# A change to a kernel

A Trainium2 kernel in raw Bass. Each change is traced through the code before it is run; then its result is given, and at the end why.

## The inputs

From the reference program:

~~~python
kernel_name = 'mk_recurrent_d1_jaxref_r2_1e5ea2'
~~~

The reference program's inputs, by name, type and shape:

~~~text
L0_attn_x: float32 [16, 1024, 512]
L0_attn_W_el: float32 [512, 24]
L0_attn_b_el: float32 [24]
L0_attn_W_le: float32 [24, 512]
L0_attn_b_le: float32 [512]
L0_ffn_router_w: float32 [8, 512]
L0_ffn_expert_weights: float32 [8, 512, 512]
~~~

## The kernel

This version passes the check below. Parts that the changes do not touch are left out, as marked.

~~~python
import math
from contextlib import ExitStack
import numpy as np
import concourse.bass as bass
from concourse import mybir
F32 = mybir.dt.float32
F16 = mybir.dt.float16
I32 = mybir.dt.int32
BF16 = mybir.dt.bfloat16
ALU = mybir.AluOpType
ACT = mybir.ActivationFunctionType
AXX = mybir.AxisListType.X
RMAX = bass.bass_isa.ReduceOp.max
P = 128
HALVES = 2
GOLAY_N, GOLAY_R = 24, 12
# ... lines 17 to 21 left out
GT = 4
U = 4
BLOCKS = (2, 4, 8, 16, 32)
def fourier_constants(E):
    H = E // 2
# ... lines 27 to 37 left out
    C = E // P
# ... lines 39 to 47 left out
    for head in (0, *range(NE - 1, 1, -1)):
        path += [(head, b) for b in range(1, NE if head == 0 else head)]
    return path
def routing_constants(NE, cap, TB):
    path = pair_path(NE)
    head, partner = np.asarray(path).T
# ... lines 54 to 62 left out
    same = np.concatenate([ramp, key, head, partner, region, carry, np.arange(P)])
    return np.concatenate([np.broadcast_to(same, (P, same.size)), lane, P * lane, own, not_before], axis=1)
def build(nc, x_in, W_el, b_el, W_le, b_le, router_w, experts, consts, out):
    B, S, E = x_in.shape
    NE = experts.shape[0]
    N = B * S
    T = N // P
    C = E // P
    H = E // 2
    CH = H // P
    Q = H // 2
    TB = U * GT
    R = T // TB
    assert R == NE and Q == P
    NL = NE + GOLAY_N
# ... lines 78 to 80 left out
    NX = NQ
    NT = NX + T
    assert NX % U == 0 and T % U == 0 and T == P
    XR = NX // U
# ... lines 85 to 90 stand in the diff
    info_dram = nc.dram_tensor("token_info", (N, INFO_W), F32, kind="Internal").ap()
    info_tiles = info_dram.rearrange("(t p) w -> p t w", p=P)
    pair_tokens = nc.dram_tensor("pair_tokens", (TROWS, P), I32, kind="Internal").ap()
    pair_slots = pair_tokens.rearrange("r (c o) -> (r c) o", o=1)
    extra_dram = nc.dram_tensor("extra_sums", (NX, P, E), F32, kind="Internal").ap()
    ctx = ExitStack()
    with ctx:
        def sb(name, shape, dt=F32):
            return ctx.enter_context(nc.sbuf_tensor(name, shape, dt))
        def sem(name):
            return ctx.enter_context(nc.semaphore(name))
        w_hi = sb("w_hi", [P, NE, C, E], F16)
        w_lo = sb("w_lo", [P, NE, C, E], F16)
        arena = sb("arena", [P, 12288])
        xbuf = sb("xbuf", [P, U, GT, E])
        xT4 = sb("xT4", [P, 2, C, GT * P])
        CW = NE + 4 * NQ + NQ * TB + P + 2 + NQ + P
        cst = sb("cst", [P, C * H + 2 * C + len(BLOCKS) + CW])
        cq_hi = sb("cq_hi", [P, 2, Q], F16)
        cq_lo = sb("cq_lo", [P, 2, Q], F16)
        c_hi = sb("c_hi", [P, CH, H], F16)
        c_lo = sb("c_lo", [P, CH, H], F16)
        wle3 = sb("wle3", [96, E], BF16)
        ident = sb("ident", [P, P])
        ident_b = sb("ident_b", [P, P], BF16)
        ident_h = sb("ident_h", [P, P], F16)
        wcat = sb("wcat", [P, C, P])
        avg = sb("avg", [P, P])
        norm2 = sb("norm2", [P, NE])
# ... lines 120 to 123 left out
        bel = sb("bel", [P, GOLAY_N])
# ... lines 125 to 141 left out
        tok = sb("tok", [P, 2, TB], I32)
# ... lines 143 to 163 left out
        psum = ctx.enter_context(nc.psum_tensor("banks", [P, 8, 512], F32))
# ... lines 165 to 172 left out
        key_c, first_c, second_c, region_c = (cst[:, o + NQ * i:o + NQ * (i + 1)] for i in range(4))
        o += 4 * NQ
        carry_c = cst[:, o:o + NQ * TB]
        o += NQ * TB
        iota_c = cst[:, o:o + P]
        o += P
        lane_c, base_c, own_c = cst[:, o:o + 1], cst[:, o + 1:o + 2], cst[:, o + 2:o + 2 + NQ]
        o += 2 + NQ
        nbefore_c = cst[:, o:o + P]
        diff = arena[:, 0:NE * CH * E].rearrange("p (s c e) -> p s c e", s=NE, c=CH)
        raw = arena[:, NE * CH * E:NE * CH * E + LH * C * E].rearrange("p (s c e) -> p s c e", s=LH, c=C)
        quart = w_lo[:, :, :, :].rearrange("p s c e -> p (s c e)").bitcast(F32).rearrange("p (s c e) -> p s c e", s=NE, c=CH)
        scr = w_hi[:, :, :, :].rearrange("p s c e -> p (s c e)").bitcast(F32)
        x01 = scr[:, 0:1024]
        junk = scr[:, 1024:2048]
        tabf = scr[:, 2048:3072].rearrange("p (c h) -> p c h", c=C)
        cf = scr[:, 3072:4096].rearrange("p (s k h) -> p s k h", s=2, k=CH)
        welraw = scr[:, 4096:4096 + C * GOLAY_N].rearrange("p (c n) -> p c n", c=C)
        welpm = scr[:, 4224:4224 + C * GOLAY_N].rearrange("p (c n) -> p c n", c=C)
        msb = scr[:, 4352:4352 + C * GOLAY_N].rearrange("p (c n) -> p c n", c=C)
        rtr = scr[0:NE, 4608:4608 + E]
        wle = scr[0:96, 5120:5120 + E]
        wlpm = scr[0:96, 5632:5632 + E]
        wlh = scr[0:96, 6144:6144 + E // 2].bitcast(BF16)
# ... lines 197 to 202 stand in the diff
        (m1, m2, mx1, mx2, zs, d2, e2, p1, p2, den, w1, w2, nlow, nhigh, fix, kmax, kmin,
         slotf) = (rsm[:, i] for i in range(18))
        oh12, ux12 = rsc[:, 2:4], rsc[:, 6:8]
        p12, w12 = (rsm[:, i:i + 2] for i in (7, 10))
        tokTf = latT[:, 0, 0:2 * P].rearrange("p (h t) -> p h t", h=2)
        to_tile = latT[:, 1, 0:2 * NT].rearrange("p (h t) -> p h t", h=2)
        onehot = xT4[:, :, :, :].rearrange("p b c n -> p (b c n)")[:, 0:T * 2 * NE].rearrange(
# ... lines 210 to 217 left out
        yp2 = raw2[:, :, H:E]
# ... lines 219 to 235 left out
            at += m
        v["st"] = v["st"].rearrange("p (r k) -> p r k", r=2)
        v["mv"] = v["mv"].rearrange("p (r k) -> p r k", r=2)
        def sems(names):
# ... lines 240 to 245 stand in the diff
        far_stored = sem("far_stored")
        c_mm, c_copied, c_lo_ready, m_mm, wel_ready, m_copied, rt_mm, wcat_raw, wmean_mm, wcat_ready, wle_ready = sems(
            "c_mm c_copied c_lo_ready m_mm wel_ready m_copied rt_mm wcat_raw wmean_mm wcat_ready wle_ready")
        norm_ready, norm_red, norm_root, wsc_ready, wpm_ready, whi_ready, wsum_ready, wlo_ready = sems(
            "norm_ready norm_red norm_root wsc_ready wpm_ready whi_ready wsum_ready wlo_ready")
        sort_init, iota_ready = sems("sort_init iota_ready")
        t1_done, t1_copied, mm1_done, latT_copied, back_done, lat_copied = sems(
            "t1_done t1_copied mm1_done latT_copied back_done lat_copied")
        stats_ready, aggr_ready, var_ready, sd_ready, newton, rstd_ready = sems(
# ... lines 255 to 264 stand in the diff
        ld_x2 = [sem(f"ld_x2_{i}") for i in range(U)]
        ld_e = [sem(f"ld_e{i}") for i in range(U)]
        stored = [sem(f"stored{i}") for i in range(2)]
        extra_stored = [sem(f"extra_stored{i}") for i in range(2)]
        inf_init, gidx_ready, sidx_ready, raw_ready, uv_ready, hi_ready, split_ready = sems(
            "inf_init gidx_ready sidx_ready raw_ready uv_ready hi_ready split_ready")
        coef_mul, coef_sum, coef_ready, x_done, x_scaled, acc_init, acc_ready = sems("coef_mul coef_sum coef_ready x_done x_scaled acc_init acc_ready")
        turned = [sem(f"turned{i}") for i in range(2)]
        uvT_done, hl_ready = sems("uvT_done hl_ready")
        split_seen, bits_seen, y_seen, sum_seen = sems("split_seen bits_seen y_seen sum_seen")
        bits_in, pad_ready, e_done, t_ready, z_ready, g_ready, y_done, y_copied, s_ready, sg_ready, o_ready = sems(
            "bits_in pad_ready e_done t_ready z_ready g_ready y_done y_copied s_ready sg_ready o_ready")
        yp_ready = sem("yp_ready")
        TURN = (0, 1, 3, 5)
        block = ctx.enter_context(nc.Block())
        def after(eng, s, v):
            if isinstance(v, int) and v <= 0:
                return
            eng.wait_ge(s, v)
        def rounds(eng, count, step, head=1):
            for i in range(head):
                for k in range(U):
                    step(i, k)
            with eng.Fori(head, count - 1) as i:
                for k in range(U):
# ... lines 290 to 295 stand in the diff
            with eng.Fori(XR + 1, MR - 1) as i:
                for k in range(U):
                    step(i, k)
            for k in range(U):
                step(MR - 1, k, last=True)
        def first_main(i):
            return isinstance(i, int) and i == XR
        def extra(i):
            return isinstance(i, int) and i < XR
# ... lines 305 to 308 left out
        def parts_free(eng, i, k):
            if extra(i) or (first_main(i) and k < 2):
                after(eng, uvT_done, i * U + k - 3)
            else:
                eng.wait_ge(turned[k % 2], turns_before(i, k))
        def at(i, k, ahead):
            return i + (k + ahead) // U, (k + ahead) % U
        def later_than_first(i):
# ... lines 317 to 331 stand in the diff
                sp.dma_start(xbuf[:, k], x_tiles[:, bass.ds((i * U + k) * GT, GT), :]).then_inc(ld_x[k], 16)
            def load_expert(e):
# ... lines 334 to 355 stand in the diff
                m, b = (i - XR) * U + k, k % 2
                sp.wait_ge(split_ready, i * U + k + 1)
                sp.sem_inc(split_seen, 1)
                sp.wait_ge(bits_in, m + 1)
                sp.sem_inc(bits_seen, 1)
                if first_main(i) and k < 2:
                    sp.wait_ge(x_done, NX - 4 + k + 1)
                else:
                    sp.wait_ge(y_done, m - 1)
                sp.sem_inc(y_seen, 1)
                sp.dma_start_transpose(facing[b], parts[b]).then_inc(turned[b], 16)
            def extra_sum(i, k):
                m = (i - XR) * U + k
                if not first_main(i):
                    sp.wait_ge(t_ready, m - U + 1)
                    sp.sem_inc(sum_seen, 1)
                which = sp.value_load(tile_exp[0:1, 2, bass.ds(m, 1)], min_val=0, max_val=NX - 1)
                sp.dma_start(ebuf[:, k], extra_dram[bass.ds(which, 1)].rearrange("o p e -> p (o e)")).then_inc(ld_e[k], 16)
# ... lines 374 to 377 left out
            for n in range(NX):
                if NX <= n + 3 < NX + 2:
                    turn_main(*at(n // U, n % U, 3))
                sp.wait_ge(acc_ready, n + 1)
                sp.dma_start(extra_dram[n], acc2[:, n % 2]).then_inc(extra_stored[n % 2], 16)
            sp.wait_ge(tiles_ready, 3)
            for b in range(2):
                sp.wait_ge(extra_stored[b], 16 * (NX // 2))
# ... lines 386 to 389 left out
        def _(pool):
            G = nc.gpsimd
            n = [0]
            def link(ins):
                n[0] += 1
                ins.then_inc(pch, 1)
                pool.wait_ge(pch, n[0])
            G.memset(wle, 0.0).then_inc(zeroed, 1)
            G.memset(wcat[:, :, :], 0.0).then_inc(zeroed, 1)
            G.memset(avg[:, :], 1.0 / E)
            G.memset(ones[:, :], 1.0).then_inc(ones_ready, 1)
            link(G.memset(ident[:, :], 0.0))
            G.affine_select(out=ident[:, :], in_=ident[:, :], compare_op=ALU.not_equal, fill=1.0, base=0,
                            pattern=[[-1, P]], channel_multiplier=1).then_inc(ident_ready, 1)
            pool.wait_ge(ident_ready, 1)
            G.tensor_copy(ident_b[:, :], ident[:, :])
            G.tensor_copy(ident_h[:, :], ident[:, :]).then_inc(ident_ready, 1)
            G.iota(tok[:, 1, :], pattern=[[P, TB]], base=-P * TB, channel_multiplier=1).then_inc(iota_ready, 1)
            link(G.memset(info[:, :, :], 0.0))
            G.memset(info_bits[:, :, :, GOLAY_N:GOLAY_N + 1], 1.0).then_inc(info_init, 1)
            def halves(e):
                w = raw[:, e % LH]
                pool.wait_ge(ld_w[e % LH], 16 * (e // LH + 1))
                G.tensor_tensor(diff[:, e], w[:, 0:CH], w[:, CH:C], ALU.subtract).then_inc(wdiff_ready, 1)
                pool.wait_ge(wdiff_ready, e + 1)
                pool.wait_ge(norm_ready, e + 1)
                G.tensor_tensor(w[:, 0:CH], w[:, 0:CH], w[:, CH:C], ALU.add).then_inc(wadd_ready, 1)
# ... lines 417 to 439 stand in the diff
                                        in_offset=bass.IndirectOffsetOnAxis(ap=trow[:, h:h + 1], axis=1)).then_inc(rows_loaded, 16)
            pool.wait_ge(info_stored, 16 * R)
            def gather(k):
                tokens = bass.IndirectOffsetOnAxis(ap=gidx[:, k:k + 1], axis=0)
                pool.indirect_dma_start(out=x2[:, k], out_offset=None, in_=x_rows, in_offset=tokens,
                                        bounds_check=N - 1, oob_is_err=False).then_inc(ld_x2[k], 16)
                pool.indirect_dma_start(out=inf2[:, k], out_offset=None, in_=info_dram, in_offset=tokens,
                                        bounds_check=N - 1, oob_is_err=False).then_inc(ld_x2[k], 16)
            def scatter_out(k):
                pool.indirect_dma_start(out=out_rows, out_offset=bass.IndirectOffsetOnAxis(ap=sidx[:, k:k + 1], axis=0),
                                        in_=o2[:, k % 2], in_offset=None,
                                        bounds_check=N - 1, oob_is_err=False).then_inc(stored[k % 2], 16)
            def extra_coef(n):
                k = n % U
                pool.wait_ge(ld_x2[k], 32 * (n // U + 1))
                after(pool, x_scaled, n - U + 1)
# ... lines 456 to 495 left out
            main_coef(XR, 1)
            main_rounds(pool, step)
            for b in range(2):
# ... lines 499 to 521 stand in the diff
                last.then_inc(c_copied, 1)
            act.wait_ge(m_mm, 1)
# ... lines 524 to 545 stand in the diff
                after(act, back_done, g - 1)
                nc.scalar.activation(latT[:, k % 2], psum[:, 2], ACT.Copy).then_inc(latT_copied, 1)
            def exps(n):
                act.wait_ge(dx_ready, n + 1)
                nc.scalar.activation(ex, dl, ACT.Exp)
                nc.scalar.activation(e2, d2, ACT.Exp).then_inc(exp_ready, 1)
            def bits_copy(n):
                act.wait_ge(corr_ready, n + 1)
                after(act, info_stored, 16 * n)
                for c in range(3):
                    last = nc.scalar.activation(info_bits[:, :, c, 0:GOLAY_N], bits.rearrange("p n t -> p t n"), ACT.Copy)
                last.then_inc(bits_copied, 1)
            def info_store(n):
# ... lines 559 to 578 stand in the diff
                if later and k == 1:
                    exps(i - 1)
                    bits_copy(i - 1)
                if k == 2:
                    act.wait_ge(var_ready, i + 1)
                    nc.scalar.activation(rt1[:, 1], rt1[:, 0], ACT.Sqrt).then_inc(sd_ready, 1)
# ... lines 585 to 596 stand in the diff
            bits_copy(R - 1)
            high(NE - 2, wscale[:, NE - 2])
            high(NE - 1, wscale[:, NE - 1])
            info_store(R - 1)
            def bits_part(i, k):
# ... lines 602 to 604 left out
                nc.scalar.activation(bits2[b], inf2[:, k, 16:64].bitcast(BF16), ACT.Copy).then_inc(bits_in, 1)
            def gather_index(i, k):
                nc.scalar.activation(gidx[:, k:k + 1], tile_tok[:, bass.ds(i * U + k, 1)], ACT.Copy).then_inc(gidx_ready, 1)
            def high_part(i, k):
# ... lines 609 to 611 left out
                nc.scalar.activation(hi4[ring(i, k)], uv2[:, b], ACT.Copy, scale=inf2[:, k, 1:2]).then_inc(hi_ready, 1)
            def turned_copy(n):
                act.wait_ge(uvT_done, n + 1)
                after(act, x_done, n - 3)
                nc.scalar.activation(hl4[n % 4], psum[:, n % 2].bitcast(F16).rearrange("p (v c n) -> p v c n", v=2, c=C),
                                     ACT.Copy).then_inc(hl_ready, 1)
            def extra_step(n):
# ... lines 619 to 630 left out
                nc.scalar.activation(t2[:, b], psum[:, 4 + k], ACT.Copy, scale=cab[:, k, 0:1]).then_inc(x_scaled, 1)
            def step(i, k, last=False):
# ... lines 633 to 638 left out
                nc.scalar.activation(ysb2[:, b, Q:E], psum[:, 2 + b, Q:E], ACT.Copy, scale=1.0 / (XS * CS)).then_inc(y_copied, 1)
# ... lines 640 to 647 left out
                nc.scalar.activation(sidx[:, k:k + 1], tile_tok[:, bass.ds(i * U + k, 1)], ACT.Copy).then_inc(sidx_ready, 1)
# ... lines 649 to 662 left out
        def _(dve):
            n = [0]
            def link(ins):
                n[0] += 1
                ins.then_inc(dch, 1)
                dve.wait_ge(dch, n[0])
# ... lines 669 to 678 left out
            dve.wait_ge(ld_x01, 16)
# ... lines 680 to 706 left out
            dve.wait_ge(ld_cst, 16)
# ... lines 708 to 727 left out
            for c in range(C):
                last = V.tensor_scalar(tabf[:, c], tab[:, c], v["q1"][:, c:c + 1], 2.0 * CS, ALU.mult, ALU.mult)
            last.then_inc(filt_ready, 1)
            dve.wait_ge(ld_small, 16 * 8)
            V.tensor_tensor(welpm[:, 0:CH], welraw[:, 0:CH], welraw[:, CH:C], ALU.add)
            V.tensor_tensor(welpm[:, CH:C], welraw[:, 0:CH], welraw[:, CH:C], ALU.subtract).then_inc(wel_ready, 1)
            V.tensor_scalar(bel[:, :], bel[:, :], -1.0, None, ALU.mult)
            V.tensor_tensor(wlr[:, 0:H], wle[:, 0:H], wle[:, H:E], ALU.add)
            link(V.tensor_tensor(wlpm[:, H:E], wle[:, 0:H], wle[:, H:E], ALU.subtract))
            V.tensor_tensor(wlpm[:, 0:Q], wlr[:, 0:Q], wlr[:, Q:H], ALU.add)
            link(V.tensor_tensor(wlpm[:, Q:H], wlr[:, 0:Q], wlr[:, Q:H], ALU.subtract))
            link(V.tensor_scalar(wlpm[:, 0:H], wlpm[:, 0:H], 0.5, None, ALU.mult))
            half = XS * CS / 2
            link(V.tensor_scalar(wlh, wlpm, half, None, ALU.mult))
            link(V.scalar_tensor_tensor(wlr, wlpm, half, wlh, ALU.mult, ALU.subtract))
# ... lines 743 to 745 left out
            V.tensor_tensor(wle3[64:96], wlr[64:96], wlm[64:96], ALU.subtract).then_inc(wle_ready, 1)
            dve.wait_ge(c_copied, 1)
            V.tensor_tensor(cqf[:, 0], cf[:, 0, 0, 0:Q], cf[:, 0, 0, Q:H], ALU.add)
            link(V.tensor_tensor(cqf[:, 1], cf[:, 0, 0, 0:Q], cf[:, 0, 0, Q:H], ALU.subtract))
# ... lines 750 to 756 stand in the diff
            dve.wait_ge(iota_ready, 1)
            link(V.tensor_copy(tokf[:, :], tok[:, 1, :]))
            dve.wait_ge(m_copied, 2)
            dve.wait_ge(zeroed, 2)
            V.tensor_tensor(wcat[:, 0:CH, NE:NL], msb[:, 0:CH], msb[:, CH:C], ALU.add)
            V.tensor_tensor(wcat[:, CH:C, NE:NL], msb[:, 0:CH], msb[:, CH:C], ALU.subtract).then_inc(wcat_raw, 1)
            dve.wait_ge(wmean_mm, 1)
            V.tensor_tensor(wcat[:, :, 0:NL], wcat[:, :, 0:NL], psum[:, 4, 0:NL].unsqueeze(1).broadcast_to([P, C, NL]),
                            ALU.subtract).then_inc(wcat_ready, 1)
# ... lines 766 to 775 left out
            def low_sums(e, scale):
                lo, hi = (t[:, bass.ds(e, 1), 0:CH].rearrange("p o c n -> p (o c) n") for t in (w_lo, w_hi))
                dve.wait_ge(whi_ready, e + 1)
                V.scalar_tensor_tensor(lo, quart[:, bass.ds(e, 1)].rearrange("p o c n -> p (o c) n"), scale[:, 1:2], hi, ALU.mult,
                                       ALU.subtract).then_inc(wsum_ready, 1)
            def low_differences(e):
                V.scalar_tensor_tensor(w_lo[:, e, CH:C], diff[:, e], wscale[:, e, 0:1], w_hi[:, e, CH:C], ALU.mult,
                                       ALU.subtract).then_inc(wlo_ready, 1)
            def stat(i, k, q):
                if q == 0:
                    dve.wait_ge(ld_x[k], 16 * (i + 1))
# ... lines 787 to 797 left out
            NONE = [None] * (U - 1) * GT
# ... lines 799 to 825 left out
            def choose(n, beside=NONE):
# ... lines 827 to 848 left out
                V.tensor_tensor(d2, m2, m1, ALU.subtract).then_inc(dx_ready, 1)
                lk(V.tensor_tensor(eq, l2, each(m2, NE), ALU.is_equal), beside[7])
                lk(V.tensor_tensor(sc, eq, along(ramp, NE), ALU.mult), beside[8])
                lk(V.tensor_reduce(mx2, over(sc), AXX, ALU.max), beside[9])
                V.tensor_tensor(oh2, sc, each(mx2, NE), ALU.is_equal)
                V.tensor_tensor(kmin, mx1, mx2, ALU.min)
                lk(V.tensor_tensor(kmax, mx1, mx2, ALU.max), beside[10])
                lk(V.scalar_tensor_tensor(kmax, kmax, float(NE), kmin, ALU.mult, ALU.add), beside[11])
                V.tensor_tensor(pairs[:, :, :], each(kmax, NQ), along(key_c, NQ), ALU.is_equal).then_inc(pairs_ready, 1)
            def weigh(n, beside=NONE):
# ... lines 859 to 861 left out
                after(dve, info_stored, 16 * n)
                V.tensor_copy(info[:, :, 0], mean4[:, :])
                V.tensor_scalar(info[:, :, 1], rstd[:, :], XS, None, ALU.mult)
                lk(V.tensor_tensor(ux12, oh12, unscale[:, :].unsqueeze(1).unsqueeze(3).broadcast_to([P, 2, NE, TB]), ALU.mult),
                   beside[0])
                lk(V.reciprocal(p1, zs), beside[1])
                lk(V.tensor_tensor(p2, e2, p1, ALU.mult), beside[2])
                lk(V.tensor_tensor(den, p1, p2, ALU.add), beside[3])
                lk(V.tensor_scalar(den, den, 1e-6, None, ALU.add), beside[4])
                lk(V.reciprocal(den, den))
                lk(V.tensor_tensor(w12, p12, each(den, 2), ALU.mult))
                V.tensor_tensor(p12, p12, w12, ALU.mult)
                lk(V.tensor_tensor(ux12, ux12, w12.unsqueeze(2).broadcast_to([P, 2, NE, TB]), ALU.mult))
# ... lines 875 to 881 stand in the diff
                dve.wait_ge(rank_mm, n + 1)
                V.tensor_scalar(tokf[:, :], tokf[:, :], float(P * TB), None, ALU.add)
                lk(V.tensor_tensor(totals[:, :, 0], totals[:, :, 0], used[:, :], ALU.add), beside[0])
                lk(V.tensor_tensor_scan(ranks.rearrange("p q t -> p (q t)"), carry_c, psum[:, 7, 0:NQ * TB], 0.0,
                                        ALU.mult, ALU.add), beside[1])
                V.tensor_copy(used[:, :], ranks[:, :, TB - 1])
# ... lines 888 to 898 stand in the diff
                following = NONE if last else tiles_of(i + 1, 0)
                if k == 1:
                    if not (isinstance(i, int) and i < 2):
                        scale_of(i - 2)
                    if not later:
                        for tile in tiles_of(i, 1) + tiles_of(i, 2) + tiles_of(i, 3):
# ... lines 905 to 911 stand in the diff
                    if later:
                        weigh(i - 1, beside=newton_steps(i))
# ... lines 914 to 928 stand in the diff
            V.memset(tvals[:, 0, 0], 1.0)
            V.memset(tcmp[:, NQ:NQ + 1], 0.0)
            V.memset(before, 0.0)
            V.memset(again[:, 0:1], 0.0)
            link(V.tensor_tensor(count, used[:, :], region_c, ALU.subtract))
            link(V.tensor_tensor_scan(end, tvals[:, 0, 0], count, 0.0, ALU.mult, ALU.add))
            link(V.tensor_tensor(start, end, count, ALU.subtract))
            V.tensor_scalar(tcmp[:, 0:NQ], start, base_c, None, ALU.is_le)
            link(V.tensor_scalar(tile_of, start, 1.0 / P, -(P - 1) / (2.0 * P), ALU.mult, ALU.add))
            V.tensor_tensor(tone[:, :], tcmp[:, 0:NQ], tcmp[:, 1:NQ + 1], ALU.subtract)
            link(V.tensor_scalar(tile_of, tile_of, 12582912.0, None, ALU.add))
            V.tensor_tensor(tvals[:, 0, 0], region_c, start, ALU.subtract)
            link(V.tensor_scalar(tile_of, tile_of, 12582912.0, None, ALU.subtract))
# ... lines 942 to 945 left out
            V.tensor_tensor(tvals[:, 1, 2], end, base, ALU.subtract)
            link(V.tensor_tensor(within, start, base, ALU.subtract))
            V.tensor_tensor(tvals[:, 1, 0], region_c, within, ALU.subtract)
# ... lines 949 to 981 left out
            V.tensor_copy(tile_exp[:, :, :], psum[0:1, 1, 0:3 * P].rearrange("o (v t) -> o v t", v=3)).then_inc(tiles_ready, 1)
# ... lines 983 to 992 left out
            V.tensor_copy(tile_tok[:, :], psum[:, 5, 0:NT]).then_inc(tiles_ready, 1)
            def halves_of(i, k):
# ... lines 995 to 999 left out
                V.tensor_tensor(raw2[:, b, 0:H], x2[:, k, 0:H], x2[:, k, H:E], ALU.add).then_inc(raw_ready, 1)
# ... lines 1001 to 1003 left out
                V.tensor_tensor(uv2[:, b, Q:H], raw2[:, b, 0:Q], raw2[:, b, Q:H], ALU.subtract).then_inc(uv_ready, 1)
            def low_part(i, k):
# ... lines 1006 to 1008 left out
                V.scalar_tensor_tensor(lo4[ring(i, k)], uv2[:, b], inf2[:, k, 1:2], hi4[ring(i, k)], ALU.mult,
                                       ALU.subtract).then_inc(split_ready, 1)
# ... lines 1011 to 1030 left out
            def step(i, k, last=False):
# ... lines 1032 to 1041 left out
                ahead = not (last and k + 2 >= U) and not early
# ... lines 1043 to 1060 left out
                for part, sign in enumerate((ALU.add, ALU.subtract)):
                    ins = V.tensor_tensor(s2[:, b, part * H:(part + 1) * H], yp2[:, b, 0:H], ysb2[:, b, H:E], sign)
# ... lines 1063 to 1080 left out
            main_rounds(dve, step)
        @block.tensor
        def _(pe):
            mm = nc.tensor.matmul
# ... lines 1085 to 1097 stand in the diff
            for s in range(2):
                pe.wait_ge(c_copied, s + 1)
                for ih in range(CH):
                    m = 2 * s + ih
                    for kc in range(CH):
                        last = nc.tensor.matmul(psum[:, 2, m * GOLAY_N:(m + 1) * GOLAY_N], cf[:, s, kc, ih * P:(ih + 1) * P],
                                                welpm[:, 2 * s + kc], start=(kc == 0), stop=(kc == CH - 1))
            last.then_inc(m_mm, 1)
            pe.wait_ge(wcat_raw, 1)
            pe.wait_ge(ones_ready, 1)
            for c in range(C):
                last = nc.tensor.matmul(psum[:, 4, 0:NL], avg[:, :], wcat[:, c, 0:NL], start=(c == 0), stop=(c == C - 1))
# ... lines 1110 to 1123 stand in the diff
                after(pe, latT_copied, g)
                for c in range(C):
                    last = mm(psum[:, 2], wcat[:, c], xT4[:, k % 2, c], start=(c == 0), stop=(c == C - 1))
                last.then_inc(mm1_done, 1)
            def turn_back(i, k):
                pe.wait_ge(latT_copied, i * U + k + 1)
                after(pe, lat_copied, i)
                pe.sem_inc(latT_seen, 1)
                for q in range(GT):
                    t = k * GT + q
                    last = nc.tensor.transpose(psum[:, 4, t * NL:(t + 1) * NL], latT[0:NL, k % 2, q * P:(q + 1) * P],
                                               ident[0:NL, 0:NL])
                last.then_inc(back_done, 1)
            def rank(n):
                pe.wait_ge(pairs_ready, n + 1)
                onehot = pairs.rearrange("p q t -> p (q t)")
                mm(psum[:, 6, 0:NQ * TB], nbefore[:, :], onehot, start=True, stop=True)
                mm(psum[:, 7, 0:NQ * TB], ones[:, :], onehot, start=True, stop=True).then_inc(rank_mm, 1)
# ... lines 1142 to 1160 stand in the diff
            pe.wait_ge(t1_copied, T)
            for v_, col in enumerate((tsel[:, 0, 2:3], tsel[:, 0, 3:4], tslot[:, 0:1])):
                last = mm(psum[0:1, 1, v_ * P:(v_ + 1) * P], col, ident[:, :], start=True, stop=True)
            last.then_inc(exps_mm, 1)
            mm(psum[:, 3, 0:2 * P], ones[:, :], tdiag[:, :, :].rearrange("p s t -> p (s t)"), start=True,
               stop=True).then_inc(spread_mm, 1)
            pe.wait_ge(rows_float, 1)
            for h in range(2):
                last = mm(psum[:, 5, 0:NT], tokTf[:, h], to_tile[:, h], start=(h == 0), stop=(h == 1))
# ... lines 1170 to 1173 left out
            def expert(ps, r, e):
                hi, lo = hl4[r][:, 0], hl4[r][:, 1]
                for c in range(C):
                    wh = w_hi[:, bass.ds(e, 1), c].rearrange("p o n -> p (o n)")
                    wl = w_lo[:, bass.ds(e, 1), c].rearrange("p o n -> p (o n)")
# ... lines 1179 to 1190 left out
            def extra_step(n):
# ... lines 1192 to 1196 left out
                expert(psum[:, 4 + k], k, PATH[n][1]).then_inc(x_done, 1)
            def step(i, k, last=False):
# ... lines 1199 to 1206 left out
                expert(psum[:, 4 + b], b, which[0]).then_inc(e_done, 1)
# ... lines 1208 to 1211 left out
                expert(psum[:, 6 + b], b, which[1]).then_inc(e_done, 1)
# ... lines 1213 to 1231 left out
def kernel(**inputs):
# ... lines 1233 to 1241 left out
    experts = arrays["in_L0_ffn_expert_weights"].shape[0]
# ... lines 1243 to 1250 left out
~~~

## The check

Each version is built for the chip and then run in the instruction-level simulator with its race detector on. The run must end, and the outputs must be finite and agree with the reference within bounds. A version can fail by a data race, a semaphore race, a deadlock, NaN or inf, wrong values, a read of memory that it has not written, or a refusal by the build. The simulator fills memory that was never written with NaN and refuses most reads of bytes that still belong to an earlier tile.

## Change 1, to the kernel above

~~~diff
--- before.py
+++ after.py
@@ -85,6 +85,8 @@
     MR = NT // U
     TROWS = NQ * T + 2 * P
     FILLS = 3
+    NL_E = 2
+    NP_E = NE - NL_E
     x_rows = x_in.rearrange("b s e -> (b s) e")
     out_rows = out.rearrange("b s e -> (b s) e")
     x_tiles = x_rows.rearrange("(t p) e -> p t e", p=P)
@@ -197,6 +199,7 @@
         wlr = scr[0:96, 6656:6656 + E]
         wlm = scr[0:96, 7168:7168 + E // 2].bitcast(BF16)
         cqf = scr[:, 7680:7680 + H].rearrange("p (s q) -> p s q", s=2)
+        late = scr[:, 4096:4096 + NL_E * C * E].rearrange("p (s c e) -> p s c e", s=NL_E, c=C)
         xb = xbuf[:, :, :, :].rearrange("p u t e -> p (u t e)")
         lg = lat[:, 0:NE]
         eq, sc, oh1, oh2, l2, ex, dl, ux = (rsc[:, i] for i in range(8))
@@ -240,6 +243,8 @@
             return [sem(x) for x in names.split()]
         ld_x01, ld_cst, ld_small, ld_router = sems("ld_x01 ld_cst ld_small ld_router")
         ld_w = [sem(f"ld_w{i}") for i in range(LH)]
+        ld_late = [sem(f"ld_late{i}") for i in range(NL_E)]
+        norm_late, late_ready = sems("norm_late late_ready")
         ld_x = [sem(f"ld_x{i}") for i in range(U)]
         dch, pch, d_ready, act_setup, filt_ready = sems("vector_chain pool_chain d_ready act_setup filt_ready")
         ident_ready, ones_ready, info_init, zeroed = sems("ident_ready ones_ready info_init zeroed")
@@ -255,10 +260,10 @@
             "stats_ready aggr_ready var_ready sd_ready newton rstd_ready")
         route_a, route_c, route_d, dx_ready, exp_ready, corr_ready, bits_copied = sems(
             "route_a route_c route_d dx_ready exp_ready corr_ready bits_copied")
-        pairs_ready, rank_mm, slot_ready, scattered, info_ready, info_stored = sems(
-            "pairs_ready rank_mm slot_ready scattered info_ready info_stored")
+        pairs_ready, rank_mm, slot_ready, info_ready, info_stored = sems(
+            "pairs_ready rank_mm slot_ready info_ready info_stored")
+        scattered = [sem(f"scattered{b}") for b in range(2)]
         slot_seen, latT_seen, o_seen = sems("slot_seen latT_seen o_seen")
-        prep_seen = sem("prep_seen")
         wdiff_ready, wadd_ready = sems("wdiff_ready wadd_ready")
         rows_ready, rows_loaded, rows_float, exps_mm, toks_mm, diag_ready, spread_mm, tiles_ready = sems(
             "rows_ready rows_loaded rows_float exps_mm toks_mm diag_ready spread_mm tiles_ready")
@@ -290,6 +295,8 @@
                     step(i, k)
             for k in range(U):
                 step(count - 1, k, last=True)
+        def turned_early(i, k):
+            return isinstance(i, int) and i == 0 and k == 0
         def main_rounds(eng, step):
             for k in range(U):
                 step(XR, k)
@@ -317,15 +324,6 @@
             return not (isinstance(i, int) and i == 0)
         @block.sync
         def _(sp):
-            sp.dma_start(x01, x_rows[0:2, :].rearrange("n e -> (n e)").partition_broadcast(P)).then_inc(ld_x01, 16)
-            sp.dma_start(cst[:, :], consts).then_inc(ld_cst, 16)
-            sp.dma_start(welraw, W_el.rearrange("(c p) n -> p c n", p=P)).then_inc(ld_small, 16)
-            sp.dma_start(bel[:, :], b_el.partition_broadcast(P)).then_inc(ld_small, 16)
-            sp.wait_ge(zeroed, 1)
-            for g in range(3):
-                sp.dma_start(wle[32 * g:32 * g + GOLAY_N, :], W_le).then_inc(ld_small, 16)
-                sp.dma_start(wle[32 * g + GOLAY_N:32 * g + GOLAY_N + 1, :], b_le.rearrange("(a e) -> a e", a=1)).then_inc(ld_small, 16)
-            sp.dma_start(rtr, router_w).then_inc(ld_router, 16)
             def load(i, k):
                 after(sp, t1_done, GT * ((i - 1) * U + k + 1))
                 after(sp, stats_ready, (i - 1) * U + k + 1)
@@ -334,22 +332,42 @@
                 after(sp, wpm_ready, e - LH + 1)
                 after(sp, norm_ready, e - LH + 1)
                 sp.dma_start(raw[:, e % LH], experts[e].rearrange("(c p) o -> p c o", p=P)).then_inc(ld_w[e % LH], 16)
+            sp.dma_start(x01, x_rows[0:2, :].rearrange("n e -> (n e)").partition_broadcast(P)).then_inc(ld_x01, 16)
+            sp.dma_start(rtr, router_w).then_inc(ld_router, 16)
+            load(0, 0)
+            sp.dma_start(cst[:, :], consts).then_inc(ld_cst, 16)
+            sp.dma_start(welraw, W_el.rearrange("(c p) n -> p c n", p=P)).then_inc(ld_small, 16)
+            sp.dma_start(bel[:, :], b_el.partition_broadcast(P)).then_inc(ld_small, 16)
+            load(0, 1)
+            sp.wait_ge(zeroed, 1)
+            for g in range(3):
+                sp.dma_start(wle[32 * g:32 * g + GOLAY_N, :], W_le).then_inc(ld_small, 16)
+                sp.dma_start(wle[32 * g + GOLAY_N:32 * g + GOLAY_N + 1, :], b_le.rearrange("(a e) -> a e", a=1)).then_inc(ld_small, 16)
             load_expert(0)
             load_expert(1)
-            load(0, 0)
-            load(0, 1)
-            load_expert(2)
             load(0, 2)
             load(0, 3)
-            load_expert(3)
             sp.wait_ge(ld_cst, 16)
             table = pair_tokens.rearrange("(p h r) c -> p h (r c)", p=P, h=FILLS)
             for h in range(FILLS):
                 sp.dma_start(table[:, h], cst[:, 0:TROWS // FILLS].bitcast(I32)).then_inc(far_stored, 16)
-            for k in range(U):
-                load(1, k)
-                load_expert(U + k)
-            with sp.Fori(2, R) as i:
+            sp.wait_ge(wle_ready, 1)
+            sp.wait_ge(c_lo_ready, 2)
+            sp.wait_ge(wcat_ready, 1)
+            for j in range(NL_E):
+                sp.dma_start(late[:, j], experts[NP_E + j].rearrange("(c p) o -> p c o", p=P)).then_inc(ld_late[j], 16)
+            load(1, 0)
+            load_expert(2)
+            load(1, 1)
+            load(1, 2)
+            load_expert(3)
+            load(1, 3)
+            load_expert(4)
+            load(2, 0)
+            load_expert(5)
+            for k in range(1, U):
+                load(2, k)
+            with sp.Fori(3, R) as i:
                 for k in range(U):
                     load(i, k)
             def turn_main(i, k):
@@ -417,23 +435,28 @@
                 pool.wait_ge(wadd_ready, e + 1)
                 G.tensor_tensor(quart[:, e, 0], w[:, 0], w[:, 1], ALU.add)
                 G.tensor_tensor(quart[:, e, 1], w[:, 0], w[:, 1], ALU.subtract).then_inc(wpm_ready, 1)
-            def scatter(i, buf=0):
+            def scatter(i, buf):
                 pool.wait_ge(slot_ready, i + 1)
                 pool.sem_inc(slot_seen, 1)
                 for t in range(TB):
                     pool.indirect_dma_start(
                         out=pair_slots, out_offset=bass.IndirectOffsetOnAxis(ap=slot[:, buf, t:t + 1], axis=0),
-                        in_=tok[:, buf, t:t + 1], in_offset=None).then_inc(scattered, 16)
-            for e in range(NE - 1):
+                        in_=tok[:, buf, t:t + 1], in_offset=None).then_inc(scattered[buf], 16)
+            pool.wait_ge(wcat_ready, 1)
+            for e in range(NP_E - 1):
                 halves(e)
-            pool.wait_ge(norm_ready, NE)
+            pool.wait_ge(norm_ready, NP_E)
+            pool.wait_ge(norm_late, NL_E)
             G.partition_all_reduce(norm_all[:, :], norm2[:, :], P, RMAX).then_inc(norm_red, 1)
-            halves(NE - 1)
+            halves(NP_E - 1)
             pool.wait_ge(far_stored, 16 * FILLS)
-            with pool.Fori(0, R - 1) as i:
-                scatter(i)
+            with pool.Fori(0, R - 2, 2) as i:
+                scatter(i, 0)
+                scatter(i + 1, 1)
+            scatter(R - 2, 0)
             scatter(R - 1, 1)
-            pool.wait_ge(scattered, 16 * T)
+            for b in range(2):
+                pool.wait_ge(scattered[b], 16 * T // 2)
             pool.wait_ge(rows_ready, 1)
             for h in range(2):
                 pool.indirect_dma_start(out=tokT[:, h], out_offset=None, in_=pair_tokens,
@@ -499,23 +522,37 @@
                 pool.wait_ge(stored[b], 16 * (T // 2))
         @block.scalar
         def _(act):
+            def turn_copy(i, k, q):
+                t = (i * U + k) * GT + q
+                act.wait_ge(t1_done, t + 1)
+                if q == 0:
+                    after(act, mm1_done, i * U + k - 1)
+                nc.scalar.activation(xT4[:, k % 2, :, q * P:(q + 1) * P], psum[:, TURN[q]].rearrange("p (c n) -> p c n", c=C),
+                                     ACT.Copy).then_inc(t1_copied, 1)
             def norm(e):
                 act.wait_ge(ld_w[e % LH], 16 * (e // LH + 1))
                 nc.scalar.activation(w_lo[:, e].bitcast(BF16), raw[:, e % LH], ACT.Square,
                                      accum_out=norm2[:, e:e + 1]).then_inc(norm_ready, 1)
+            def late_norm(j):
+                act.wait_ge(ld_late[j], 16)
+                nc.scalar.activation(w_lo[:, NP_E + j].bitcast(BF16), late[:, j], ACT.Square,
+                                     accum_out=norm2[:, NP_E + j:NP_E + j + 1]).then_inc(norm_late, 1)
             act.wait_ge(d_ready, 1)
             nc.scalar.activation(v["sd"], v["ve"], ACT.Sqrt).then_inc(act_setup, 1)
+            for q in range(GT):
+                turn_copy(0, 0, q)
             act.wait_ge(d_ready, 2)
             nc.scalar.activation(v["ly"], v["cnt"], ACT.Ln).then_inc(act_setup, 1)
             act.wait_ge(d_ready, 3)
             nc.scalar.activation(v["s1"], v["arg"], ACT.Sin, scale=0.5)
             nc.scalar.activation(v["q1"], v["arg"], ACT.Sin, scale=0.25)
             nc.scalar.activation(v["q2"], v["ph"], ACT.Sin, scale=0.5).then_inc(act_setup, 1)
+            for q in range(GT):
+                turn_copy(0, 1, q)
             norm(0)
-            norm(1)
             for s in range(2):
                 act.wait_ge(c_mm, s + 1)
-                cps = psum[:, s].rearrange("p (k h) -> p k h", k=CH)
+                cps = psum[:, 6 + s].rearrange("p (k h) -> p k h", k=CH)
                 last = nc.scalar.activation(cf[:, s], cps, ACT.Copy)
                 if s == 1:
                     last = nc.scalar.activation(c_hi[:, :, :], cps, ACT.Copy)
@@ -524,22 +561,15 @@
             nc.scalar.activation(msb, psum[:, 2, 0:C * GOLAY_N].rearrange("p (c n) -> p c n", c=C), ACT.Copy,
                                  scale=1.0 / CS).then_inc(m_copied, 1)
             act.wait_ge(rt_mm, 1)
-            nc.scalar.activation(wcat[:, :, 0:NE], psum[:, 3, 0:C * NE].rearrange("p (c n) -> p c n", c=C),
+            nc.scalar.activation(wcat[:, :, 0:NE], psum[:, 4, H:H + C * NE].rearrange("p (c n) -> p c n", c=C),
                                  ACT.Copy).then_inc(m_copied, 1)
-            norm(2)
+            norm(1)
             def high(e, scale):
                 parts = w_hi[:, bass.ds(e, 1)].rearrange("p o c n -> p (o c) n")
                 nc.scalar.activation(parts[:, 0:CH], quart[:, bass.ds(e, 1)].rearrange("p o c n -> p (o c) n"), ACT.Copy,
                                      scale=scale[:, 1:2])
                 nc.scalar.activation(parts[:, CH:C], diff[:, bass.ds(e, 1)].rearrange("p o c n -> p (o c) n"), ACT.Copy,
                                      scale=scale[:, 0:1]).then_inc(whi_ready, 1)
-            def turn_copy(i, k, q):
-                t = (i * U + k) * GT + q
-                act.wait_ge(t1_done, t + 1)
-                if q == 0:
-                    after(act, mm1_done, i * U + k - 1)
-                nc.scalar.activation(xT4[:, k % 2, :, q * P:(q + 1) * P], psum[:, TURN[q]].rearrange("p (c n) -> p c n", c=C),
-                                     ACT.Copy).then_inc(t1_copied, 1)
             def latT_copy(i, k):
                 g = i * U + k
                 act.wait_ge(mm1_done, g + 1)
@@ -559,20 +589,23 @@
                 act.wait_ge(info_ready, n + 1)
                 act.wait_ge(bits_copied, n + 1)
                 act.dma_start(info_tiles[:, bass.ds(n * TB, TB), :], info[:, :, :]).then_inc(info_stored, 16)
-            NORM_AT = [(0, 1), (0, 2), (0, 3), (1, 0), (1, 2)]
+            NORM_AT = {(0, 3): 2, (1, 0): 3, (1, 1): 4, (1, 2): 5}
+            LATE_AT = {(0, 1): 0, (0, 2): 1}
             def step1(i, k, last=False):
                 ahead = not (last and k + 1 >= U)
                 later = later_than_first(i)
                 head = isinstance(i, int) and i < 2
-                if ahead:
+                if ahead and not turned_early(i, k):
                     turn_copy(*at(i, k, 1), 0)
                     turn_copy(*at(i, k, 1), 1)
                 latT_copy(i, k)
-                if ahead:
+                if ahead and not turned_early(i, k):
                     turn_copy(*at(i, k, 1), 2)
                     turn_copy(*at(i, k, 1), 3)
+                if head and (i, k) in LATE_AT:
+                    late_norm(LATE_AT[i, k])
                 if head and (i, k) in NORM_AT:
-                    norm(3 + NORM_AT.index((i, k)))
+                    norm(NORM_AT[i, k])
                 if head and (i, k) == (1, 3):
                     act.wait_ge(norm_red, 1)
                     nc.scalar.activation(norm_all[:, :], norm_all[:, :], ACT.Sqrt).then_inc(norm_root, 1)
@@ -585,12 +618,11 @@
                 if not head and k == 0:
                     info_store(i - 2)
                 if not head and k == 3:
-                    act.wait_ge(wpm_ready, NE)
+                    act.wait_ge(wpm_ready, NP_E)
+                    act.wait_ge(late_ready, NL_E)
                     act.wait_ge(wsc_ready, i)
                     high(i - 2, wsc[:, 0])
             act.wait_ge(info_init, 1)
-            for q in range(GT):
-                turn_copy(0, 0, q)
             rounds(act, R, step1, head=2)
             info_store(R - 2)
             exps(R - 1)
@@ -750,7 +782,7 @@
             link(V.tensor_scalar(cq_hi[:, :, :], cqf, 0.5, None, ALU.mult))
             V.scalar_tensor_tensor(cq_lo[:, :, :], cqf, 0.5, cq_hi[:, :, :], ALU.mult, ALU.subtract).then_inc(c_lo_ready, 1)
             dve.wait_ge(c_copied, 2)
-            V.tensor_tensor(c_lo[:, :, :], psum[:, 1].rearrange("p (k h) -> p k h", k=CH), c_hi[:, :, :],
+            V.tensor_tensor(c_lo[:, :, :], psum[:, 7].rearrange("p (k h) -> p k h", k=CH), c_hi[:, :, :],
                             ALU.subtract).then_inc(c_lo_ready, 1)
             V.tensor_copy(nbefore[:, :], nbefore_c)
             V.tensor_copy(used[:, :], region_c).then_inc(sort_init, 1)
@@ -875,7 +907,7 @@
                 V.tensor_tensor(info[:, :, 2], p1, p2, ALU.add)
                 V.tensor_tensor(info[:, :, 8:8 + NE].rearrange("p t e -> p e t"), ux12[:, 0], ux12[:, 1],
                                 ALU.add).then_inc(info_ready, 1)
-            def place(n, buf=0, beside=NONE):
+            def place(n, buf, earlier, beside=NONE):
                 lk = chain(route_d, 5 * n)
                 totals = psum[:, 7, 0:NQ * TB].rearrange("p (q t) -> p q t", q=NQ)
                 within = psum[:, 6, 0:NQ * TB].rearrange("p (q t) -> p q t", q=NQ)
@@ -888,11 +920,18 @@
                 lk(V.tensor_tensor(slots[:, :, :], within, ranks[:, :, :], ALU.add), beside[2])
                 lk(V.tensor_tensor(slots[:, :, :], slots[:, :, :], pairs[:, :, :], ALU.mult), beside[3])
                 lk(V.tensor_reduce(slotf, over(slots), AXX, ALU.add))
-                if not buf:
-                    after(dve, scattered, 16 * TB * n)
+                after(dve, scattered[buf], 16 * TB * earlier)
                 V.tensor_copy(tok[:, buf, :], tokf[:, :])
                 V.tensor_copy(slot[:, buf, :], slotf).then_inc(slot_ready, 1)
-            def step1(i, k, last=False):
+            def late_halves(j):
+                w, e = late[:, j], NP_E + j
+                dve.wait_ge(ld_late[j], 16)
+                link(V.tensor_tensor(diff[:, e], w[:, 0:CH], w[:, CH:C], ALU.subtract))
+                dve.wait_ge(norm_late, j + 1)
+                link(V.tensor_tensor(w[:, 0:CH], w[:, 0:CH], w[:, CH:C], ALU.add))
+                V.tensor_tensor(quart[:, e, 0], w[:, 0], w[:, 1], ALU.add)
+                V.tensor_tensor(quart[:, e, 1], w[:, 0], w[:, 1], ALU.subtract).then_inc(late_ready, 1)
+            def step1(i, k, buf, earlier, last=False):
                 later = later_than_first(i)
                 if later and k == 0:
                     choose(i - 1, beside=tiles_of(i, 1) + tiles_of(i, 2) + tiles_of(i, 3))
@@ -905,7 +944,9 @@
                             tile()
                     deviations(i)
                 if later and k == 2:
-                    place(i - 1, beside=following)
+                    place(i - 1, buf, earlier, beside=following)
+                if not later and k == 2:
+                    late_halves(0)
                 if k == 3:
                     if isinstance(i, int) and i == 1:
                         scales()
@@ -914,15 +955,25 @@
                     else:
                         for step in following + newton_steps(i):
                             step()
+                        late_halves(1)
                     if not (isinstance(i, int) and i < 2):
                         low_sums(i - 2, wsc[:, 0])
             dve.wait_ge(sort_init, 1)
             dve.wait_ge(info_init, 1)
             for tile in tiles_of(0, 0):
                 tile()
-            rounds(dve, R, step1, head=2)
+            for i in range(3):
+                for k in range(U):
+                    step1(i, k, (i + 1) % 2, (i - 1) // 2)
+            with dve.Fori(1, R // 2 - 1) as j:
+                for k in range(U):
+                    step1(2 * j + 1, k, 0, j)
+                for k in range(U):
+                    step1(2 * j + 2, k, 1, j)
+            for k in range(U):
+                step1(R - 1, k, 0, R // 2 - 1, last=True)
             choose(R - 1)
-            place(R - 1, 1)
+            place(R - 1, 1, R // 2 - 1)
             weigh(R - 1)
             count, end, start, tile_of, base, within, before, live, again = (tq[:, c] for c in range(9))
             dve.wait_ge(slot_ready, R)
@@ -1085,13 +1136,24 @@
             pe.wait_ge(ident_ready, 2)
             pe.wait_ge(ld_router, 16)
             for c in range(C):
-                last = nc.tensor.transpose(psum[:, 3, c * NE:(c + 1) * NE], rtr[:, c * P:(c + 1) * P], ident[0:NE, 0:NE])
+                last = nc.tensor.transpose(psum[:, 4, H + c * NE:H + (c + 1) * NE], rtr[:, c * P:(c + 1) * P], ident[0:NE, 0:NE])
             last.then_inc(rt_mm, 1)
+            def turn(i, k, q):
+                t = (i * U + k) * GT + q
+                if q == 0:
+                    pe.wait_ge(ld_x[k], 16 * (i + 1))
+                after(pe, t1_copied, t - GT + 1)
+                for c in range(C):
+                    last = nc.tensor.transpose(psum[:, TURN[q], c * P:(c + 1) * P], xbuf[:, k, q, c * P:(c + 1) * P], ident[:, :])
+                last.then_inc(t1_done, 1)
+            for k in range(2):
+                for q in range(GT):
+                    turn(0, k, q)
             pe.wait_ge(filt_ready, 1)
             for s in range(2):
                 for ih in range(CH):
                     for kc in range(CH):
-                        last = nc.tensor.matmul(psum[:, s, ih * H:(ih + 1) * H], tabf[:, 2 * s + kc, ih * P:(ih + 1) * P],
+                        last = nc.tensor.matmul(psum[:, 6 + s, ih * H:(ih + 1) * H], tabf[:, 2 * s + kc, ih * P:(ih + 1) * P],
                                                 tab[:, 2 * s + kc], start=(kc == 0), stop=(kc == CH - 1))
                 last.then_inc(c_mm, 1)
             pe.wait_ge(wel_ready, 1)
@@ -1110,14 +1172,6 @@
             last.then_inc(wmean_mm, 1)
             pe.wait_ge(c_lo_ready, 2)
             pe.wait_ge(wcat_ready, 1)
-            def turn(i, k, q):
-                t = (i * U + k) * GT + q
-                if q == 0:
-                    pe.wait_ge(ld_x[k], 16 * (i + 1))
-                after(pe, t1_copied, t - GT + 1)
-                for c in range(C):
-                    last = nc.tensor.transpose(psum[:, TURN[q], c * P:(c + 1) * P], xbuf[:, k, q, c * P:(c + 1) * P], ident[:, :])
-                last.then_inc(t1_done, 1)
             def logits(i, k):
                 g = i * U + k
                 pe.wait_ge(t1_copied, GT * (g + 1))
@@ -1142,19 +1196,17 @@
             def step1(i, k, last=False):
                 ahead = not (last and k + 1 >= U)
                 nxt = at(i, k, 1)
-                if ahead:
+                if ahead and not turned_early(i, k):
                     turn(*nxt, 0)
                     turn(*nxt, 1)
                 logits(i, k)
                 if later_than_first(i) and k == 2:
                     rank(i - 1)
-                if ahead:
+                if ahead and not turned_early(i, k):
                     turn(*nxt, 2)
                     turn(*nxt, 3)
                 turn_back(i, k)
             pe.wait_ge(sort_init, 1)
-            for q in range(GT):
-                turn(0, 0, q)
             rounds(pe, R, step1)
             rank(R - 1)
             pe.wait_ge(diag_ready, 1)
~~~

### Trace

1. The diff in order.
- Constants NL_E=2 and NP_E=NE-2.
- `late`, a view of `scr` from word 4096.
- New semaphores `ld_late[2]`, `norm_late`, `late_ready`. `scattered` becomes two, `prep_seen` goes.
- `turned_early`.
- SP load order, and two expert loads into `late`.
- Pool: a `wcat_ready` wait, halves for NP_E experts, scatter alternating buffers.
- ACT: early turn copies, `late_norm`, filter in banks 6/7, router in bank 4, new norm schedule.
- DVE: bank 7, `place(n, buf, earlier)`, `late_halves`, loop unrolled by two.
- PE: router into bank 4, turns of (0,0) and (0,1) early, filter into banks 6/7.

2. Sizes. The layout gives E=512, C=4, CH=2, and T=P=128 with TB=16 gives R=NE=8. `scr` holds 8*4*512/2 = 8192 words. `late` spans 4096 to 8192, so it fits exactly and covers `w_hi` experts 4 to 7. `arena` has 8192 words of `diff` and 4096 of `raw`, so LH=2.

3. Does the `late` DMA overwrite live scratch? It covers welraw, welpm, msb, rtr, wle, wlpm, wlh, wlr, wlm and cqf. SP waits `wle_ready` 1, `c_lo_ready` 2 and `wcat_ready` 1. The wle family is last read at the `wle_ready` instruction. cqf is last read by the `cq_lo` op, which gives `c_lo_ready` 1. msb is read before `wcat_raw`. welpm is read before `m_mm`, which leads through `m_copied` to `wcat_raw`. rtr is read by PE before `rt_mm`, which leads to `m_copied` 2. `wcat_ready` follows all of these. Printed readers are all covered.

4. Does `high` overwrite `late` before it is read? `high(i - 2)` touches expert 4 only at i=6, and even i=2 first waits `late_ready` 2. Both `late_halves` calls must finish first. ACT's own late reads raise `norm_late`, which DVE awaits before the in-place add.

5. `late_halves(j)`: the `diff` read is linked before the add; the add is linked before the `quart` writes. `quart[e]` shares bytes with `w_lo[e]`, where `late_norm` writes its junk output. The wait `norm_late` j+1 precedes the quart writes. `low_sums` waits `whi_ready`, which ACT raises after `late_ready`. The same-engine read-after-write is therefore carried by semaphores, as the Trainium skill's VectorE page requires.

6. Who fills `norm2` before the all-reduce? Columns 0 to 5 come through `norm_ready` 6, columns 6 and 7 through `norm_late` 2, and Pool waits both.

7. Is there a cycle in setup? PE needs ident, router and ld_x[0] for turn(0,0). turn(0,1,0) has t=4 and waits `t1_copied` 1; q=3 waits 4. ACT makes those four copies after only `d_ready` 1, then copies t=4..7 after its Sin work. PE then waits `filt_ready`, which DVE reaches with `act_setup`. Norm(0) needs only load_expert(0), issued after `zeroed` 1. Pool's `wcat_ready` wait needs ident, zeroed, iota and ones, all raised earlier in Pool. No cycle.

8. First trips of SP. load(1,0) needs `t1_done` 4 and `stats_ready` 1. load_expert(2) needs `wpm_ready` 1. load(1,1) and load(1,2) need `t1_done` 8 and 12; 12 comes from PE step (0,1). load_expert(3) needs `wpm_ready` 2. load(1,3) needs 16, from PE step (0,2). load_expert(4) needs `norm_ready` 3, at ACT (0,3). load(2,0) needs `t1_done` 20 and `stats_ready` 5, from PE and DVE at (0,3). load_expert(5) needs `norm_ready` 4, at ACT (1,0), before norm(5) at (1,2). Each precedes its consumer.

9. The late path. ACT runs late_norm(0) in (0,1) and late_norm(1) in (0,2). DVE waits for them at k=2 and k=3. PE and ACT at (0,1) and (0,2) need no DVE result except `var_ready` 1, given by DVE at k=1. The SP issue of the late loads precedes load(1,0). At (1,3) ACT waits `norm_red`, which needs halves(0..4), norm(5) and both late norms, all earlier. This closes too.

10. PSUM. Router transposes use bank 4, columns 256 to 287. ACT reads them before `m_copied` 2, and the mean matmul starts after `wcat_raw`. Bank 4 has no overlap in time. Filter banks 6 and 7: ACT reads bank 7 before `c_copied` 2, then DVE reads it before `c_lo_ready` 2. PE's next use is rank, after `pairs_ready`. Bank 2 holds m until `wcat_ready`, and logits come later. Turn banks 0, 1, 3 and 5 no longer hold filter or router results; each reuse waits `t1_copied`.

11. Is (0,1) turned once? PE and ACT both skip `at(0,0,1)` in step (0,0). In step (0,1), turn(0,2,0) has t=8 and waits `t1_copied` 5; its copy waits `mm1_done` 1, so xT4[:, 0] is free. Counts stay in order.

12. Slot buffers. DVE steps 1 and 2 place n=0 (buf 0, earlier 0) and n=1 (buf 1, 0). j=1 gives n=2 (0,1) and n=3 (1,1); j=2 gives n=4 (0,2) and n=5 (1,2). Step 7 gives n=6 (0,3), and the tail n=7 (1,3). Step 0 passes earlier=-1 and never calls place. Pool's Fori(0,6,2) scatters 0 to 5, then 6 in buf 0 and 7 in buf 1, matching.

13. Can another scatter's increments satisfy the wait on `scattered[buf]`? One round adds 256. n=2 waits 256 on `scattered[0]`, and the next buf-0 scatter needs `slot_ready` 3, raised only after that wait. The value is exact, unlike a shared semaphore for two rounds in flight, which the skill's DMA page warns about. Final totals are 4*256 = 1024 = 16*T//2. Scatters of rounds n and n+1 can now overlap in DRAM, at different slots; the earlier code overlapped rounds 6 and 7 and 16 scatters within each round.

14. `tok[:, 1]` first holds the iota. It is copied into `tokf` with a link before place(1) overwrites it.

15. Left-out lines might wait `norm_ready` or `wpm_ready` for NE, use `xT4` in setup, or name `prep_seen`. Apart from the early turn copies into `xT4`, no printed line does, and the printed waits were changed consistently. Four more semaphores are added net; the total is not counted here.

16. Weighing. No fault follows from the printed lines. The riskiest new access is the DMA into `late` over setup scratch, closed by SP's waits `wle_ready`, `c_lo_ready` 2 and `wcat_ready`, with `late_ready` 2 guarding the later overwrite. The forecast is a pass.

Verdict before the run: it passes the check (chance of passing: 82 in 100).

### Result

The version passed the check. It also gave the right result on a Trainium2 chip.

## Why change 1 passed

A near version failed with a semaphore race:

~~~text
SemaphoreRace: DVE (I-3110) waits for semaphore $167 scattered >= 256, which can be met by Pool (I-668) (incremented it to 16), Pool (I-671) (incremented it to 32), Pool (I-674) (incremented it to 48), Pool (I-677) (incremented it to 64), Pool (I-680) (incremented it to 80), Pool (I-683) (incremented it to 96), Pool (I-686) (incremented it to 112), Pool (I-689) (incremented it to 128), Pool (I-692) (incremented it to 144), Pool (I-695) (incremented it to 160), Pool (I-698) (incremented it to 176), Pool (I-701) (incremented it to 192), Pool (I-704) (incremented it to 208), Pool (I-707) (incremented it to 224), Pool (I-710) (incremented it to 240), Pool (I-713) (incremented it to 256) and also [cut]
~~~

From that version to this one (the hunks that bear on the fault; 2 others are left out):

~~~diff
--- before.py
+++ after.py
@@ -261,6 +261,7 @@
         route_a, route_c, route_d, dx_ready, exp_ready, corr_ready, bits_copied = sems(
             "route_a route_c route_d dx_ready exp_ready corr_ready bits_copied")
-        pairs_ready, rank_mm, slot_ready, scattered, info_ready, info_stored = sems(
-            "pairs_ready rank_mm slot_ready scattered info_ready info_stored")
+        pairs_ready, rank_mm, slot_ready, info_ready, info_stored = sems(
+            "pairs_ready rank_mm slot_ready info_ready info_stored")
+        scattered = [sem(f"scattered{b}") for b in range(2)]
         slot_seen, latT_seen, o_seen = sems("slot_seen latT_seen o_seen")
         wdiff_ready, wadd_ready = sems("wdiff_ready wadd_ready")
@@ -441,5 +442,5 @@
                     pool.indirect_dma_start(
                         out=pair_slots, out_offset=bass.IndirectOffsetOnAxis(ap=slot[:, buf, t:t + 1], axis=0),
-                        in_=tok[:, buf, t:t + 1], in_offset=None).then_inc(scattered, 16)
+                        in_=tok[:, buf, t:t + 1], in_offset=None).then_inc(scattered[buf], 16)
             pool.wait_ge(wcat_ready, 1)
             for e in range(NP_E - 1):
@@ -455,5 +456,6 @@
             scatter(R - 2, 0)
             scatter(R - 1, 1)
-            pool.wait_ge(scattered, 16 * T)
+            for b in range(2):
+                pool.wait_ge(scattered[b], 16 * T // 2)
             pool.wait_ge(rows_ready, 1)
             for h in range(2):
@@ -919,6 +921,5 @@
                 lk(V.tensor_tensor(slots[:, :, :], slots[:, :, :], pairs[:, :, :], ALU.mult), beside[3])
                 lk(V.tensor_reduce(slotf, over(slots), AXX, ALU.add))
-                if not (isinstance(n, int) and n < 2):
-                    dve.wait_ge(scattered, 16 * TB * (n - 1))
+                after(dve, scattered[buf], 16 * TB * earlier)
                 V.tensor_copy(tok[:, buf, :], tokf[:, :])
                 V.tensor_copy(slot[:, buf, :], slotf).then_inc(slot_ready, 1)
@@ -944,5 +945,5 @@
                     deviations(i)
                 if later and k == 2:
-                    place(i - 1, buf, beside=following)
+                    place(i - 1, buf, earlier, beside=following)
                 if not later and k == 2:
                     late_halves(0)
@@ -964,14 +965,14 @@
             for i in range(3):
                 for k in range(U):
-                    step1(i, k, (i + 1) % 2)
-            with dve.Fori(3, R - 1, 2) as i:
+                    step1(i, k, (i + 1) % 2, (i - 1) // 2)
+            with dve.Fori(1, R // 2 - 1) as j:
                 for k in range(U):
-                    step1(i, k, 0)
+                    step1(2 * j + 1, k, 0, j)
                 for k in range(U):
-                    step1(i + 1, k, 1)
+                    step1(2 * j + 2, k, 1, j)
             for k in range(U):
-                step1(R - 1, k, 0, last=True)
+                step1(R - 1, k, 0, R // 2 - 1, last=True)
             choose(R - 1)
-            place(R - 1, 1)
+            place(R - 1, 1, R // 2 - 1)
             weigh(R - 1)
             count, end, start, tile_of, base, within, before, live, again = (tq[:, c] for c in range(9))
~~~

The place most likely to break is the reuse of `tok` and `slot` now that two scatter rounds may be in flight. One round is 16 DMAs of 16, so it adds 256. In the near version, round n=2 wanted round 0 finished and waited `scattered >= 256`. Round 1 was already allowed by `slot_ready` 2 and raised the same semaphore. The message names that wait, lists increments up to 256, says "and also", and is cut. The part cut off very likely names round 1's increments.

The DMA page supplies the rule: DMAs finish independently, and two in flight that share one semaphore can meet a wait before the earlier one has landed, so each in-flight slot needs its own.

Here `.then_inc(scattered[buf], 16)` and `after(dve, scattered[buf], 16 * TB * earlier)` split the counts. For n=2 the wait is 256 on `scattered[0]`. The next buffer-0 round needs `slot_ready` 3, raised only after that wait, so only round 0 can meet it. For n=6 the wait is 768, the sum of rounds 0, 2 and 4. Both final waits are 1024. Before the change, buffer 0 waited for all earlier rounds, and only rounds 6 and 7 overlapped, with no partial wait between them.

The near version's effect on a chip is not run.

The trace in hindsight. The forecast was right. Step 13 decided it: it asked whether another scatter's increments could meet the wait, and closed that with `slot_ready` 3 and per-buffer counts of 256. Step 12 supplied the arguments, and all eight (buf, earlier) pairs recount correctly. The load thresholds 4, 8, 12, 16 and 20 and the `late` range 4096 to 8192 also recount. Step 15 left open unseen lines and the semaphore total; the passing build and run settle that neither breaks this version. Step 3 rested on the printed readers of the scratch only.

To carry over. When a change lets two rounds of DMAs be in flight on alternating buffers, check that each buffer's reuse wait is on a semaphore that the other round in flight does not raise, and that every increment the wait does not count is ordered after the wait or after the increments it counts.
